# A change to a kernel

A Trainium2 kernel in Tile for eight cores. Each change is traced through the code before it is run; then its result is given, and at the end why.

## The inputs

From the reference program:

~~~python
kernel_name = 'mk_adj_preln_d2_adj_r2_d45499'
_drawn_inputs = setup_float32
def setup_float32(seed: int=0):
    np.random.seed(seed)
    _w = jnp.asarray
    def _rec_inputs():
        import jax
        import jax.numpy as jnp
        _gk = jax.random.key(0)
        x = -8.776e-05 + 1 * jax.random.normal(jax.random.fold_in(_gk, 1), (10000, 128), jnp.float32)
        _a = jax.random.bernoulli(jax.random.fold_in(_gk, 2), 0.0016, (10000, 10000))
        _a = jnp.logical_or(_a, jnp.eye(10000, dtype=bool))
        _af = _a.astype(jnp.float32)
        _af = _af * jax.random.uniform(jax.random.fold_in(_gk, 3), (10000, 10000), jnp.float32, 0.05, 1)
        adj = _af
        return (x, adj)
    x, adj = _rec_inputs()
    def _L0_gnn_setup():
        import jax, jax.numpy as jnp
        import numpy as np
        N_USER = 10000
        N_ITEM = 10000
        HID = 128
        key = jax.random.key(0)
        k1, k2, k3, k4, k5, k6, k7 = jax.random.split(key, 7)
        scale = 1.0 / np.sqrt(HID)
        return {'user_feat': jax.random.normal(k1, (N_USER, HID), dtype=jnp.float32), 'item_feat': jax.random.normal(k2, (N_ITEM, HID), dtype=jnp.float32), 'adj': jax.random.uniform(k3, (N_USER, N_ITEM), dtype=jnp.float32), 'W_item': jax.random.uniform(k4, (HID, HID), dtype=jnp.float32, minval=-scale, maxval=scale), 'b_item': jax.random.uniform(k5, (HID,), dtype=jnp.float32, minval=-scale, maxval=scale), 'W_user': jax.random.uniform(k6, (HID, HID), dtype=jnp.float32, minval=-scale, maxval=scale), 'b_user': jax.random.uniform(k7, (HID,), dtype=jnp.float32, minval=-scale, maxval=scale)}
    _L0_gnn_all = _L0_gnn_setup()
    _L0_gnn_in = {k: v for k, v in _L0_gnn_all.items() if k in ('item_feat', 'W_item', 'b_item', 'W_user', 'b_user')}
    del _L0_gnn_all
    def _L1_gnn_setup():
        import jax, jax.numpy as jnp
        import numpy as np
        key = jax.random.key(0)
        k1, k2, k3, k4 = jax.random.split(key, 4)
        N, F_in, F_out = (4096, 128, 128)
        x = jax.random.normal(k1, (N, F_in), dtype=jnp.float32)
        adj = jax.random.uniform(k2, (N, N), dtype=jnp.float32)
        lim = 1.0 / np.sqrt(F_in)
        W = jax.random.uniform(k3, (F_out, F_in), dtype=jnp.float32, minval=-lim, maxval=lim)
        b = jax.random.uniform(k4, (F_out,), dtype=jnp.float32, minval=-lim, maxval=lim)
        return {'x': x, 'adj': adj, 'W': W, 'b': b}
    _L1_gnn_all = _L1_gnn_setup()
    _L1_gnn_in = {k: v for k, v in _L1_gnn_all.items() if k in ('W', 'b')}
    del _L1_gnn_all
    return {'x': x, 'adj': adj, 'L0_gnn_item_feat': _L0_gnn_in['item_feat'], 'L0_gnn_W_item': _L0_gnn_in['W_item'], 'L0_gnn_b_item': _L0_gnn_in['b_item'], 'L0_gnn_W_user': _L0_gnn_in['W_user'], 'L0_gnn_b_user': _L0_gnn_in['b_user'], 'L1_gnn_W': _L1_gnn_in['W'], 'L1_gnn_b': _L1_gnn_in['b']}
def setup_float32(seed=0):
    import zlib
    import numpy as np
    out = dict(_drawn_inputs(seed))
    spreads = {}
    factors = {}
    for name, (base, spread) in spreads.items():
        noise = np.random.default_rng([zlib.crc32(name.encode()), seed]).standard_normal(out[name].shape)
        drawn = base * np.exp(spread * noise) if base else spread * noise
        out[name] = jnp.asarray(drawn.astype(out[name].dtype))
    for name, factor in factors.items():
        out[name] = (out[name] * factor).astype(out[name].dtype)
    return out
def setup_inputs():
    return {k: jnp.asarray(v).astype(jnp.bfloat16) for k, v in setup_float32(0).items()}
~~~

## The kernel

This version passes the check below.

~~~python
import contextlib
from concourse import mybir
from concourse.kernels.custom_comms.operand import get_peer_info
from concourse.libnrt import PhysicalAddress, logical_to_physical_core_id
from concourse.masks import make_identity
BF16 = mybir.dt.bfloat16
F32 = mybir.dt.float32
U32 = mybir.dt.uint32
ACT = mybir.ActivationFunctionType
ALU = mybir.AluOpType
F = 128
RP = 1250
G = 10
NROW = [128] * 9 + [98]
NK = [8] * 9 + [7]
EPS = 1e-5
GROUPS = [list(range(8))]
BANKS = [[0, 1, 2, 3], [4, 5, 6, 7], [8, 9]]
SEQ = [9, 0, 1, 2, 3, 4, 5, 6, 7, 8]
ORDER = [9, 0, 4, 1, 5, 2, 6, 3, 8, 7]
CHUNKS = [(0, 1), (2, 3), (4,), (5, 6), (7, 8), (9,)]
N_BIG = 23
EARLY = [0, 9, 9, 9, 9, 9, 12, 16, 99, 0]
AHEAD = [0, 4, 4, 4, 4, 4, 0, 0, 10, 0]
FILL = [0] + [1] * 9
MID = [5, 2, 4, 6, 6, 5, 6, 5, 0, 5]
SUMS = 4
LOOPS = 3
FREE = 7
HOLD = [0, 0, 1, 6, 5, 7, 6, 6, 99, 0]
BEFORE = 17
LAG = [1] * 10
SURE = [9] + [1] * 9
N_SMALL = 14
IN_FLIGHT = 5
def input_shard_spec():
    rows = ("core_a", "core_b", "hbm")
    return {"x": (rows, None), "adj": (rows, None)}
def to_rank0(arm):
    chip = arm.logical - arm.logical % 8
    def core(rank):
        return PhysicalAddress.from_phys(logical_to_physical_core_id(chip + rank, arm.node_id_4), node_id=arm.pa.node_id)
    peers = sum(bin(get_peer_info(core(r), core(0)).peer_dma_mask).count("1") for r in range(1, 8))
    return arm.logical % 8, get_peer_info(arm.pa, core(0)), peers
def kernel(tc, ins, outs):
    nc = tc.nc
    x, adj, item = ins["x"], ins["adj"], ins["L0_gnn_item_feat"]
    ov = outs[0].rearrange("(r n) f -> r n f", r=8)
    mine = [nc.dram_tensor(f"mine{g}", [16, NK[g] * F], BF16) for g in range(G)]
    land = [nc.dram_tensor(f"land{g}", [7, n, F], BF16) for g, n in enumerate(NROW)]
    with (
        tc.sbuf_pool(name="const", bufs=1) as cp,
        tc.sbuf_pool(name="adjb", bufs=N_BIG) as apb,
        tc.sbuf_pool(name="adjs", bufs=N_SMALL) as aps,
        tc.sbuf_pool(name="stage", bufs=3) as sp,
        tc.sbuf_pool(name="work", bufs=2) as wp,
        tc.psum_pool(name="acc0", bufs=2) as pa0,
        tc.psum_pool(name="acc1", bufs=1) as pa1,
        tc.psum_pool(name="psm", bufs=1) as psm,
    ):
        sup = cp.tile([128, 79, F], BF16, name="sup")
        itm = cp.tile([128, 79, F + 2], BF16, name="itm")
        with contextlib.ExitStack() as es:
            es.enter_context(tc.manual_schedule())
            flight = []
            def load(g, h):
                t = sp.tile([128, 4, 2, 640], BF16, name="stg")
                lo, w = 640 * h, 640 - 30 * h
                base = 128 * g
                n = NROW[g]
                full = n // 32
                if n < 128:
                    nc.vector.memset(t[:, 3, :, :].bitcast(U32), 0)
                av = adj[base:base + 32 * full, :].rearrange("(b r) (q s c) -> q r b s c", b=full, q=4, s=2)
                for q in range(4):
                    for z in range(2):
                        d = nc.sync.dma_start(out=t[32 * q:32 * q + 32, 0:full, z, 0:w], in_=av[q][:, :, z, lo:lo + w])
                        flight.append(d.ins)
                        if g != SEQ[0] and len(flight) > IN_FLIGHT:
                            tc.add_manual_dep(
                                d.ins, flight[-1 - IN_FLIGHT].name,
                                mybir.DependencyInfo(mybir.DependencyClass.Sync, mybir.DependencyReason.DATA),
                                reason="loads in flight")
                if n < 128:
                    few = t[:, 3, :, :].rearrange("(q r) s w -> r q s w", q=4)
                    aw = adj[base + 96:base + n, :].rearrange("r (q s c) -> r q s c", q=4, s=2)
                    for r in range(n - 96):
                        nc.gpsimd.dma_start(out=few[r][:, :, 0:w], in_=aw[r][:, :, lo:lo + w])
                return t
            def new_tiles():
                return [(apb if len(c) > 1 else aps).tile([128, 4 * len(c), 128], U32,
                                                          name="adjB" if len(c) > 1 else "adjS") for c in CHUNKS]
            def flip(t, tiles, j, b, n):
                m = 32 * b
                c = CHUNKS[j]
                off = 64 * c[0] - 320 * (j // 3)
                u = t[:, b:b + n, :, :].bitcast(U32)
                if j in (2, 5):
                    w = 4 if j == 2 else 3
                    nc.vector.transpose(
                        tiles[j][:, 0:w, m:m + 32 * n].rearrange("p t (b m) -> p b t m", b=n),
                        u[:, :, :, off:off + 16 * w].rearrange("p b s (c t) -> p b t s c", t=w))
                    if j == 5:
                        nc.vector.transpose(
                            tiles[5][:, 3, :].bitcast(BF16)[:, m:m + 32 * n].rearrange("p (b m) -> p b m", b=n),
                            t[:, b:b + n, :, 594:610])
                else:
                    for i in range(n):
                        nc.vector.transpose(
                            tiles[j][:, :, m + 32 * i:m + 32 * i + 32],
                            u[:, i, :, off:off + 128].rearrange("p s (g c t) -> p g t s c", g=2, c=16, t=4))
            def lhs(tiles, k):
                if k == 78:
                    return tiles[5][:, 3, :].bitcast(BF16)[:, 0:128]
                c, i = k // 8, k % 8
                j = next(j for j, cc_ in enumerate(CHUNKS) if c in cc_)
                b = 4 * (c - CHUNKS[j][0]) + i // 2
                return tiles[j][:, b, :].bitcast(BF16).rearrange("p (m e) -> p m e", e=2)[:, :, i % 2]
            def slots(cols):
                return [k for c in cols for k in range(8 * c, 8 * c + NK[c])]
            adjT = {}
            iv = item.rearrange("(r o) f -> r o f", r=8)
            def load_item(g, eng):
                k = 8 if g < 9 else 6
                eng.dma_start(
                    out=sup[:, 8 * g:8 * g + k, :],
                    in_=iv[:, 128 * g:128 * g + 16 * k, :].rearrange("r (c k) f -> r c (k f)", k=k))
            xt = cp.tile([128, G, F], BF16, name="xt")
            nc.gpsimd.memset(xt[:, 9, :], 0.0)
            xs = cp.tile([128, G, F], F32, name="xs")
            pairs = xs[:, 0:4, :].bitcast(BF16)
            sel = xs[:, 4:6, :].rearrange("p a f -> p (a f)").bitcast(BF16).rearrange(
                "p (h e j i) -> p h e j i", h=2, e=2, i=2)
            nc.vector.memset(xs[:, 4:6, :], 0.0)
            nc.scalar.dma_start(out=pairs, in_=x[0:1024, :].rearrange("(a q e) f -> q a (e f)", q=128, e=2))
            nc.scalar.dma_start(out=xt[:, 8, :], in_=x[1024:1152, :])
            nc.scalar.dma_start(out=xt[0:98, 9, :], in_=x[1152:1250, :])
            st0 = [load(SEQ[0], 0)]
            ident = cp.tile([128, 128], BF16, name="ident")
            make_identity(nc, ident[:])
            ones = cp.tile([128, 128], BF16, name="ones")
            nc.gpsimd.memset(ones[:], 1.0 / 128)
            epst = cp.tile([128, 1], F32, name="epst")
            nc.gpsimd.memset(epst[:], EPS)
            root = cp.tile([128, 1], F32, name="root")
            nc.scalar.activation(root[:], epst[:], ACT.Sqrt, bias=epst[:])
            wld, bias, rows = {}, {}, {}
            def load_w(wn, spare):
                wld[wn] = wp.tile([128, 128], BF16, name=spare)
                nc.gpsimd.dma_start(out=wld[wn][:], in_=ins[wn][:, :])
            def load_b(bn, spare):
                t = wp.tile([128, F], BF16, name=spare)
                nc.gpsimd.dma_start(out=t[0:1, :], in_=ins[bn].rearrange("(o f) -> o f", o=1)[:, :])
                rows[bn] = t
            for wn, spare in (("L0_gnn_W_user", "ag"), ("L0_gnn_W_item", "agT"), ("L1_gnn_W", "dg")):
                load_w(wn, spare)
            for bn, spare in (("L0_gnn_b_user", "hr"), ("L0_gnn_b_item", "sd"), ("L1_gnn_b", "hT")):
                load_b(bn, spare)
            for g in range(5):
                load_item(g, nc.sync)
            st0.append(load(SEQ[0], 1))
            for g in range(5, G):
                load_item(g, nc.sync)
            nc.sync.dma_start(out=sup[:, 78, :], in_=iv[:, 1234:1250, :])
            zero = cp.tile([128, 512], BF16, name="zero")
            nc.gpsimd.memset(zero[:], 0.0)
            nc.gpsimd.dma_start(out=mine[9][0:14, 6 * F:7 * F], in_=zero[0:14, 0:F])
            def transposed(src, dst):
                pt = psm.tile([128, 128], BF16, name="ptr")
                nc.tensor.transpose(pt[:], src, ident[:])
                nc.scalar.copy(dst, pt[:])
            for e in range(2):
                nc.vector.tensor_copy(sel[:, :, e, :, e], ident[:].rearrange("p (h j) -> p h j", h=2))
            for i in range(2):
                px = psm.tile([128, 4, F], F32, name="ps")
                for j in range(4):
                    a, h = divmod(4 * i + j, 2)
                    for e in range(2):
                        nc.tensor.matmul(px[:, j, :], sel[:, h, e, :, :].rearrange("p j i -> p (j i)"),
                                         pairs[:, a, e * F:(e + 1) * F], start=(e == 0), stop=(e == 1))
                nc.scalar.copy(xt[:, 4 * i:4 * i + 4, :], px[:])
            wT = {}
            for wn in wld:
                wT[wn] = cp.tile([128, 128], BF16, name=f"T{wn}")
                transposed(wld[wn][:], wT[wn][:])
            acc1 = [pa1.tile([128, len(b), F], F32, name=f"accb{i}") for i, b in enumerate(BANKS)]
            slot = {g: (acc1[i], j) for i, b in enumerate(BANKS) for j, g in enumerate(b)}
            for i, b in enumerate(BANKS):
                nc.tensor.matmul(acc1[i][:].rearrange("p j f -> p (j f)"), zero[:, 0:128], zero[:, 0:128 * len(b)],
                                 start=True, stop=True, skip_group_check=True)
            nc.vector.memset(itm[:, 0:78, F:F + 2], 1.0)
            tiles = new_tiles()
            adjT[SEQ[0]] = tiles
            def copy_item(g, copy=nc.vector.tensor_copy):
                k = 8 if g < 9 else 6
                copy(itm[:, 8 * g:8 * g + k, 0:F], sup[:, 8 * g:8 * g + k, :])
            mv0 = cp.tile([128, G, 2], F32, name="mv0")
            rs0 = cp.tile([128, G], F32, name="rs0")
            nm0 = cp.tile([128, G], F32, name="nm0")
            def stats(lo, hi):
                for g in range(lo, hi):
                    st = wp.tile([128, 6], F32, name="bst")
                    nc.vector.bn_stats(st[:], xt[:, g, :])
                    nc.vector.bn_aggr(mv0[:, g, :], st[:])
            def roots(lo, hi):
                nc.scalar.activation(rs0[:, lo:hi], mv0[:, lo:hi, 1], ACT.Sqrt, bias=epst[:])
            def scales(lo, hi):
                nc.vector.reciprocal(rs0[:, lo:hi], rs0[:, lo:hi])
                nc.vector.scalar_tensor_tensor(nm0[:, lo:hi], mv0[:, lo:hi, 0], -1.0, rs0[:, lo:hi],
                                               ALU.mult, ALU.mult)
            first = ((8, G), (0, 4))
            for lo, hi in first:
                stats(lo, hi)
                roots(lo, hi)
            pb = psm.tile([128, 4, F], F32, name="ps")
            for i, bn in enumerate(rows):
                bias[bn] = cp.tile([128, F], BF16, name=f"B{bn}")
                nc.tensor.matmul(pb[:, i, :], ones[0:1, :], rows[bn][0:1, :], start=True, stop=True)
                nc.scalar.activation(bias[bn][:], pb[:, i, :], ACT.Copy, scale=128.0)
            def flips(g, halves):
                return [(flip, (halves[j // 3], adjT[g], j, b, 4 if j in (2, 5) else 1))
                        for j in range(6) for b in ((0,) if j in (2, 5) else range(4))]
            fl = flips(SEQ[0], st0)
            def take(seq, n):
                for _ in range(min(n, len(seq))):
                    f, a = seq.pop(0)
                    f(*a)
            valid = cp.tile([128, 1], F32, name="valid")
            nc.vector.tensor_reduce(valid[:], ident[:].rearrange("p (a b) -> p a b", b=16)[:, :, 14:16],
                                    mybir.AxisListType.XY, ALU.add)
            nc.vector.tensor_copy(itm[:, 78, F:F + 1], valid[:])
            take(fl, 4)
            for lo, hi in first:
                scales(lo, hi)
            copy_item(0)
            take(fl, 4)
            copy_item(1)
            take(fl, 1)
            for g in range(2, 5):
                copy_item(g)
            take(fl, 9)
            copy_item(8)
            copy_item(9)
            nc.vector.tensor_scalar(itm[:, 78, 0:F], sup[:, 78, :], valid[:], None, ALU.mult)
            def layer0_mm(g, acc, cols):
                for k in slots(cols):
                    nc.tensor.matmul(acc[:], lhs(adjT[g], k), itm[:, k, 0:F + 1], start=(k == 0), stop=(k == 78))
            done = set()
            def layer1(r, c):
                bank, j = slot[r]
                done.add((r, c))
                for k in slots([c]):
                    if r == 9:
                        nc.tensor.matmul(bank[:, j, 0:98], sup[:, k, :], lhs(adjT[r], k)[:, 0:98],
                                         start=False, stop=(k == 78), skip_group_check=True)
                    else:
                        nc.tensor.matmul(bank[:, j, :], lhs(adjT[r], k), sup[:, k, :],
                                         start=False, stop=(k == 78), skip_group_check=True)
            dis = cp.tile([128, G], F32, name="dis")
            def warm(n):
                for _ in range(n):
                    nc.tensor.matmul(acc1[1][:].rearrange("p j f -> p (j f)"), zero[:, 0:128], zero[:, :],
                                     start=False, stop=False, skip_group_check=True)
            user = cp.tile([128, G, F], BF16, name="user")
            def user_act(lo, hi):
                for g in range(lo, hi):
                    nc.scalar.activation(user[:, g, :], xt[:, g, :], ACT.Relu, bias=nm0[:, g:g + 1], scale=rs0[:, g:g + 1])
            def user_t(lo, hi):
                pt = psm.tile([128, 4, 128], BF16, name="ptr")
                for i in range(hi - lo):
                    nc.tensor.transpose(pt[:, i, :], user[:, lo + i, :], ident[:])
                t = wp.tile([128, 4, 128], BF16, name="hTu", bufs=1)
                nc.scalar.copy(t[:, 0:hi - lo, :], pt[:, 0:hi - lo, :])
                return t
            def user_mm(t, lo, hi):
                pu = psm.tile([128, 4, F], F32, name="py")
                for i in range(hi - lo):
                    nc.tensor.matmul(pu[:, i, :], ones[:], bias["L0_gnn_b_user"][:], start=True, stop=False)
                    nc.tensor.matmul(pu[:, i, :], t[:, i, :], wT["L0_gnn_W_user"][:], start=False, stop=True)
                nc.scalar.copy(user[:, lo:hi, :], pu[:, 0:hi - lo, :])
            user_act(8, G)
            warm(6)
            ut = user_t(8, G)
            user_act(0, 4)
            for g in range(5, 8):
                copy_item(g, nc.scalar.copy)
            acc = pa0.tile([128, F + 1], F32, name="acc")
            layer0_mm(SEQ[0], acc, range(5))
            user_mm(ut, 8, G)
            layer0_mm(SEQ[0], acc, range(5, G))
            def self_loop(step, g, sd):
                if step < LOOPS:
                    bank, j = slot[g]
                    if g == 9:
                        nc.tensor.matmul(bank[:, j, 0:98], sd[:], ident[:, 0:98],
                                         start=False, stop=False, skip_group_check=True)
                    else:
                        nc.tensor.matmul(bank[:, j, :], ident[:], sd[:], start=False, stop=False, skip_group_check=True)
                    return
                nc.vector.scalar_tensor_tensor(xs[:, g, :], sd[:], dis[:, g:g + 1], xs[:, g, :], ALU.mult, ALU.add)
            pend = []
            def scratch():
                t = wp.tile([128, 4, 128], BF16, name="hTu", bufs=1)
                return t[:, :, :].rearrange("p a b -> p (a b)")[:, 0:2 * F].bitcast(F32)
            exchange = contextlib.ExitStack()
            cc = exchange.enter_context(tc.collective(replica_groups=GROUPS, shared_outs=[sup[:]], sems=G))
            last = None
            for step, g in enumerate(SEQ):
                fl = []
                if step > 0:
                    acc = nxt
                if step + 1 < G:
                    nxt = pa0.tile([128, F + 1], F32, name="acc")
                if step + 1 < G:
                    after = SEQ[step + 1]
                    s0, s1 = last or (load(after, 0), load(after, 1))
                    adjT[after] = new_tiles()
                    fl = flips(after, (s0, s1))
                todo = [(layer1, (r, c)) for c in SEQ for r in SEQ
                        if (r, c) not in done and max(SEQ.index(r), SEQ.index(c) + LAG[step]) <= step]
                if step == 9:
                    todo = sorted(todo, key=lambda p: (p[1][1] == SEQ[8], ORDER.index(p[1][0])))[0:BEFORE]
                sure = [p for p in todo if SEQ.index(p[1][1]) + SURE[step] <= step]
                todo = [p for p in todo if p not in sure]
                ag = wp.tile([128, F], BF16, name="ag")
                nc.scalar.copy(ag[:], acc[:, 0:F])
                rsum = wp.tile([128, 1], F32, name="rsum")
                nc.scalar.copy(rsum[:], acc[:, F:F + 1])
                if step < SUMS:
                    dg = wp.tile([128, 128], BF16, name="dg")
                    nc.scalar.activation(dg[:], ident[:], ACT.Copy, scale=rsum[:])
                if step == 7:
                    last = (load(SEQ[9], 0), load(SEQ[9], 1))
                take(sure, FILL[step])
                agT = wp.tile([128, 128], BF16, name="agT")
                transposed(ag[:], agT[:])
                take(sure, FILL[step] if step != 2 else 0)
                py = psm.tile([128, F], F32, name="py")
                nc.tensor.matmul(py[:], agT[:], wT["L0_gnn_W_item"][:], start=True, stop=(step >= SUMS))
                if step < SUMS:
                    nc.tensor.matmul(py[:], dg[:], bias["L0_gnn_b_item"][:], start=False, stop=False)
                    nc.tensor.matmul(py[:], ident[:], user[:, g, :], start=False, stop=True)
                take(sure, FILL[step] if not 2 <= step <= 4 else 0)
                take(fl, EARLY[step])
                take(pend, 1)
                if step == 0:
                    stats(4, 8)
                x1 = xs[:, g, :]
                if step < SUMS:
                    nc.vector.scalar_tensor_tensor(x1, py[:], 0.0, xt[:, g, :], ALU.max, ALU.add)
                else:
                    sides = scratch()
                    nc.vector.scalar_tensor_tensor(sides, bias["L0_gnn_b_item"][:], rsum[:], user[:, g, :],
                                                   ALU.mult, ALU.add)
                    nc.vector.tensor_tensor(sides, sides, py[:], ALU.add)
                    nc.vector.scalar_tensor_tensor(x1, sides, 0.0, xt[:, g, :], ALU.max, ALU.add)
                isz = wp.tile([128, 1], F32, name="isz")
                nc.vector.tensor_scalar(isz[:], rsum[:], -1.0, None, ALU.is_equal)
                st = wp.tile([128, 6], F32, name="bst")
                nc.vector.bn_stats(st[:], x1)
                sq = wp.tile([128, 2], F32, name="sq")
                nc.vector.scalar_tensor_tensor(sq[:, 0:1], rsum[:], 1.0, isz[:], ALU.add, ALU.add)
                mv = wp.tile([128, 2], F32, name="bmv")
                nc.vector.bn_aggr(mv[:], st[:])
                nc.vector.tensor_scalar(sq[:, 1:2], mv[:, 1:2], EPS, None, ALU.add)
                rt = wp.tile([128, 2], F32, name="rt")
                nc.scalar.activation(rt[:], sq[:], ACT.Sqrt)
                take(fl, 1)
                ri = wp.tile([128, 2], F32, name="ri")
                nc.vector.reciprocal(ri[:], rt[:])
                nm = wp.tile([128, 1], F32, name="nm")
                nc.vector.scalar_tensor_tensor(nm[:], mv[:, 0:1], -1.0, ri[:, 1:2], ALU.mult, ALU.mult)
                nc.vector.scalar_tensor_tensor(dis[:, g:g + 1], isz[:], 0.0, ri[:, 0:1], ALU.is_equal, ALU.mult)
                if step >= FREE:
                    db = scratch()
                    nc.vector.tensor_scalar(db, bias["L1_gnn_b"][:], dis[:, g:g + 1], None, ALU.mult)
                hr = wp.tile([128, F], BF16, name="hr")
                nc.scalar.activation(hr[:], x1, ACT.Relu, bias=nm[:], scale=ri[:, 1:2])
                if step == 0:
                    roots(4, 8)
                    scales(4, 8)
                if step > 4:
                    take(sure, min(MID[step], len(sure) - 1))
                if step == 0:
                    ut = user_t(0, 4)
                    warm(6)
                if step + 1 < G:
                    layer0_mm(after, nxt, range(AHEAD[step]))
                if step <= 4:
                    take(sure, min(MID[step], len(sure) - 1))
                hT = wp.tile([128, 128], BF16, name="hT")
                transposed(hr[:], hT[:])
                ahead = AHEAD[step]
                if step == 1:
                    layer0_mm(after, nxt, [ahead])
                    ahead += 1
                else:
                    take(sure, FILL[step])
                ps = psm.tile([128, F], F32, name="ps")
                if step < FREE:
                    nc.tensor.matmul(ps[:], ones[:], bias["L1_gnn_b"][:], start=True, stop=False)
                nc.tensor.matmul(ps[:], hT[:], wT["L1_gnn_W"][:], start=(step >= FREE), stop=True)
                sd = wp.tile([128, F], BF16, name="sd")
                if step >= FREE:
                    nc.vector.scalar_tensor_tensor(sd[:], ps[:], dis[:, g:g + 1], db, ALU.mult, ALU.add)
                else:
                    nc.scalar.activation(sd[:], ps[:], ACT.Copy, scale=dis[:, g:g + 1])
                if g < 9:
                    nc.gpsimd.dma_start(out=mine[g][:, :].rearrange("c (k f) -> (c k) f", k=8), in_=sd[:])
                else:
                    nc.gpsimd.dma_start(out=mine[g][:, 0:6 * F].rearrange("c (k f) -> c k f", k=6), in_=sd[0:96, :])
                    nc.gpsimd.dma_start(out=mine[g][14:16, 6 * F:7 * F], in_=sd[96:98, :])
                dst = sup[:, 8 * g:8 * g + NK[g], :].rearrange("p k f -> p (k f)")
                inc = cc.remote_dma_broadcast_einops(dst, mine[g][:, :], remote_sem=cc.sems[g],
                                                     repeat="R c f -> S (R c) f")
                cc.wait_inc(cc.sems[g], inc, acquire=[dst])
                if step == 0:
                    user_act(4, 8)
                take(fl, 99)
                pend = [(self_loop, (step, g, sd))]
                todo = sure + todo
                n = max(0, len(todo) - HOLD[step])
                rest = [[c for c in cols if c >= ahead] for cols in CHUNKS]
                rest = [cols for cols in rest if cols] if step + 1 < G else []
                for i, cols in enumerate(rest):
                    take(todo, n * (i + 1) // len(rest) - n * i // len(rest))
                    layer0_mm(after, nxt, cols)
                    if step == 0 and i == 0:
                        user_mm(ut, 0, 4)
                    if step == 0 and i == 1:
                        ut = user_t(4, 8)
                    if step == 0 and i == 3:
                        user_mm(ut, 4, 8)
                if not rest:
                    take(todo, n)
            take(pend, 1)
            exchange.close()
            co = es.enter_context(tc.collective(replica_groups=GROUPS, shared_outs=[t[:, :, :] for t in land],
                                                sems=G, stream="out"))
            def finish(r, rows):
                n = NROW[r]
                nc.vector.scalar_tensor_tensor(xt[0:n, r, :], rows, dis[0:n, r:r + 1], xs[0:n, r, :], ALU.mult, ALU.add)
                ship(r, n)
            def finish_turned(r, t):
                pt = psm.tile([128, 128], BF16, name="ptr")
                nc.tensor.transpose(pt[0:98, :], t[:, 0:98], ident[:])
                finish(r, pt[0:98, :])
            def ship(r, n):
                nc.scalar.dma_start(out=ov[0, 128 * r:128 * r + n, :], in_=xt[0:n, r, :])
                for arm in tc.SwitchCoreId([mybir.EngineType.Pool, mybir.EngineType.SP]):
                    rank, to, peers = to_rank0(arm)
                    if rank == 0:
                        if r == ORDER[0]:
                            co.wait_entry_barrier(synchronizes=[])
                        co.wait_inc(co.sems[r], peers, acquire=[land[r][:, :, :]])
                        nc.sync.dma_start(out=ov[1:8, 128 * r:128 * r + n, :], in_=land[r][:, :, :])
                    else:
                        co.remote_dma(land[r][rank - 1, :, :], xt[0:n, r, :], remote_sem=co.sems[r], pid=to.peer_pid,
                                      routing_id=to.peer_routing_id, dma_engine_mask=to.peer_dma_mask)
            late = None
            for r in ORDER:
                bank, j = slot[r]
                for c in range(G):
                    if (r, c) not in done:
                        layer1(r, c)
                        if late:
                            finish_turned(*late)
                            late = None
                if r == 9:
                    t = wp.tile([128, 128], BF16, name="agT")
                    nc.scalar.copy(t[:, 0:98], bank[:, j, 0:98])
                    late = (r, t)
                else:
                    finish(r, bank[0:NROW[r], j, :])
~~~

## The check

Each version is built for the chip and then run in the instruction-level simulator with its race detector on. The run must end, and the outputs must be finite and agree with the reference within bounds. A version can fail by a data race, a semaphore race, a deadlock, NaN or inf, wrong values, a read of memory that it has not written, or a refusal by the build. The simulator fills memory that was never written with NaN and refuses most reads of bytes that still belong to an earlier tile. Tile gives a tile its slot at its first write; tiles of one tag take their slots in the order in which the code first writes them, while other ready work may be reordered; a deadlock over slots is found when the kernel is built. The race detector takes semaphore waits and drains, with what follows from them, as order. Queue order serves between TensorE's matmuls and transposes, except in the row-tile case below; on another engine it does not order a compute instruction's write after an earlier compute instruction's read, whatever the distance. It also counts as data races, when nothing orders them, two engines on one PSUM bank and 32-partition quadrant, reads included; two matmuls from different row tiles of one tiling mode into one bank and quadrant; and two Pool instructions in which different Q7 cores both read or both write the same 16 partitions, the cores being counted from each operand's start partition. A wait on an engine's compute instruction covers its earlier compute instructions. Most reads of SBUF or PSUM bytes last written under another tensor's name are refused, padding included.

## Change 1, to the kernel above

~~~diff
--- before.py
+++ after.py
@@ -238,6 +238,7 @@
             take(fl, 1)
             for g in range(2, 5):
                 copy_item(g)
+            stats(4, 8)
             take(fl, 9)
             copy_item(8)
             copy_item(9)
@@ -282,6 +283,8 @@
             warm(6)
             ut = user_t(8, G)
             user_act(0, 4)
+            roots(4, 8)
+            scales(4, 8)
             for g in range(5, 8):
                 copy_item(g, nc.scalar.copy)
             acc = pa0.tile([128, F + 1], F32, name="acc")
@@ -343,8 +346,15 @@
                 take(sure, FILL[step] if not 2 <= step <= 4 else 0)
                 take(fl, EARLY[step])
                 take(pend, 1)
-                if step == 0:
-                    stats(4, 8)
+                isz = wp.tile([128, 1], F32, name="isz")
+                sq = wp.tile([128, 2], F32, name="sq")
+                def zero_degree():
+                    nc.vector.tensor_scalar(isz[:], rsum[:], -1.0, None, ALU.is_equal)
+                def degree():
+                    nc.vector.scalar_tensor_tensor(sq[:, 0:1], rsum[:], 1.0, isz[:], ALU.add, ALU.add)
+                if step < SUMS:
+                    zero_degree()
+                    degree()
                 x1 = xs[:, g, :]
                 if step < SUMS:
                     nc.vector.scalar_tensor_tensor(x1, py[:], 0.0, xt[:, g, :], ALU.max, ALU.add)
@@ -354,12 +364,12 @@
                                                    ALU.mult, ALU.add)
                     nc.vector.tensor_tensor(sides, sides, py[:], ALU.add)
                     nc.vector.scalar_tensor_tensor(x1, sides, 0.0, xt[:, g, :], ALU.max, ALU.add)
-                isz = wp.tile([128, 1], F32, name="isz")
-                nc.vector.tensor_scalar(isz[:], rsum[:], -1.0, None, ALU.is_equal)
+                if step >= SUMS:
+                    zero_degree()
                 st = wp.tile([128, 6], F32, name="bst")
                 nc.vector.bn_stats(st[:], x1)
-                sq = wp.tile([128, 2], F32, name="sq")
-                nc.vector.scalar_tensor_tensor(sq[:, 0:1], rsum[:], 1.0, isz[:], ALU.add, ALU.add)
+                if step >= SUMS:
+                    degree()
                 mv = wp.tile([128, 2], F32, name="bmv")
                 nc.vector.bn_aggr(mv[:], st[:])
                 nc.vector.tensor_scalar(sq[:, 1:2], mv[:, 1:2], EPS, None, ALU.add)
@@ -376,9 +386,6 @@
                     nc.vector.tensor_scalar(db, bias["L1_gnn_b"][:], dis[:, g:g + 1], None, ALU.mult)
                 hr = wp.tile([128, F], BF16, name="hr")
                 nc.scalar.activation(hr[:], x1, ACT.Relu, bias=nm[:], scale=ri[:, 1:2])
-                if step == 0:
-                    roots(4, 8)
-                    scales(4, 8)
                 if step > 4:
                     take(sure, min(MID[step], len(sure) - 1))
                 if step == 0:
~~~

### Trace

1. The hunks in order.
 - Hunk 1 adds `stats(4, 8)` after `copy_item(2..4)`. It reads `xt[:, 4:8, :]`, writes `mv0[:, 4:8, :]` and takes four tiles of tag `bst` (two slots), all on VectorE.
 - Hunk 2 adds `roots(4, 8)` (ScalarE) and `scales(4, 8)` (VectorE) after `user_act(0, 4)`, touching `rs0[:, 4:8]` and `nm0[:, 4:8]`.
 - Hunk 3 removes the step-0 `stats(4, 8)`, moves the `tile()` calls of `isz` and `sq` up, defines `zero_degree` and `degree`, and calls both before `x1` when `step < 4`.
 - Hunk 4 replaces the inline `isz` and `sq[:, 0:1]` writes by calls for `step >= 4`.
 - Hunk 5 removes the step-0 `roots` and `scales`.
 No PSUM tile, semaphore, shape or DMA is altered.

2. Hunk 1, source of the reads. Is `xt[:, 4:8, :]` written before the new call? The loop `for i in range(2)` ends with `nc.scalar.copy(xt[:, 4 * i:4 * i + 4, :], px[:])`. Trip i=1 covers groups 4 to 7 and is coded well above. Those bytes come from selection matmuls over `pairs`, which need `sel`, filled by VectorE copies coded earlier still. So VectorE waits on ScalarE, which waits on TensorE, which waits on earlier VectorE work and on the `pairs` load. That chain has no cycle, and `stats(0, 4)` already crossed the same chain for trip i=0.

3. Hunk 1, slots of `bst`. The first writes now run groups 8, 9, 0, 1, 2, 3, 4, 5, 6, 7, then step 0. With two slots, group 4 takes group 2's slot, group 5 group 3's, and so on. Each earlier tile's only reader is its own `bn_aggr`, coded directly before the next group's `bn_stats`, on VectorE. A slot request therefore waits only on VectorE work already queued ahead. Step 0 takes group 6's slot, long finished. No slot cycle arises.

4. Hunk 1, the bytes written. `mv0[:, 4:8, :]` belongs to `mv0`, whose columns 8:10 and 0:4 were written earlier by the same function. The readers of those other columns, `roots(8, 10)`, `roots(0, 4)` and the first `scales`, touch disjoint bytes. The VectorE neighbours, `copy_item(4)` before and the flips after, use `itm`, `sup`, the stage tiles and the `adjT` tiles. Nothing overlaps.

5. Hunk 2, `roots(4, 8)`. It reads `mv0[:, 4:8, 1]`, written by hunk 1's `bn_aggr` on VectorE, and `epst`, set by GpSimd long before. It is the first write of `rs0[:, 4:8]`. The preceding ScalarE work, `user_act(0, 4)`, reads `rs0[:, 0:4]` and `nm0[:, 0:4]`, different columns. The wait from VectorE to ScalarE is one that Tile derives from the tile accesses.

6. Hunk 2, `scales(4, 8)`. Does VectorE now block on something that itself needs later VectorE work? `reciprocal(rs0[:, 4:8])` waits on ScalarE's Sqrt. In front of that Sqrt, ScalarE has `user_act(8, 10)`, the `hTu` copy of `user_t(8, 10)` and `user_act(0, 4)`. The copy waits on two transposes, which follow `warm(6)` on TensorE. Those need `zero`, `user[:, 8:10]`, `ident`, the `acc1` banks and the `ptr` slot. The `ptr` slot was last used by the weight transposes, evacuated by ScalarE earlier in its queue. The first `scales` calls, needed by both `user_act` calls, sit on VectorE ahead of the new reciprocal. The flips of group 9 are ahead of it as well and wait only on the `st0` loads. Nothing in this set waits on VectorE work after the new reciprocal.

7. Can layer 0 of group 9 be held up in a loop? `layer0_mm(SEQ[0], acc, ...)` reads the flipped tiles and `itm`. Chunks 0 to 4 and 8, 9 of `itm` come from VectorE before the new reciprocal. Chunks 5 to 7 come from `copy_item(g, nc.scalar.copy)`, after the new Sqrt on ScalarE. The Sqrt needs only `mv0` and `epst`, so those copies follow without VectorE's reciprocal. No cycle.

8. The consumer of the scales. `user_act(4, 8)` stays in step 0 after the broadcast and reads `nm0` and `rs0` for groups 4 to 7. Hunk 5 removes the later writers, but hunk 2 places `scales(4, 8)` earlier in code, so both operands hold final values. Hunk 3 deletes the old statistics and hunk 5 the old roots and scales, so nothing is inverted twice: `reciprocal` runs in place exactly once per column.

9. Hunk 3, name binding. `isz` and `sq` are created before the functions are called, and `rsum` is set earlier in the same trip. The closures look names up when called, and every call is in the trip that defines them. For step 3, `step < 4` calls both early and the later branches are false. For step 4 the early branch is skipped and both calls run in the old places. For step 9 likewise. Each step writes each column exactly once.

10. Hunk 3, read before write of `sq`. `rt` reads both columns through `nc.scalar.activation(rt[:], sq[:], ACT.Sqrt)`. Column 0 comes from `degree`, and column 1 from `tensor_scalar(sq[:, 1:2], ...)`, coded just before. Both precede `rt` for every step. `isz` is written by `zero_degree` directly before `degree` reads it. That is a back-to-back VectorE read after write. The Trainium skill's VectorE page warns that the engine's drain does not make such a pair safe without a semaphore; Tile derives the wait for such a pair from the tile accesses, and this pair is a plain tile dependency.

11. Hunk 3, slot reuse at the earlier place. Two slots per tag mean step 2 reuses step 0's. The last reader of `isz` at step 0 is the `dis` instruction on VectorE. `sd` of step 0 on ScalarE reads `dis[:, g:g + 1]`, so it follows that read. `rsum` of step 2 is copied on ScalarE after the `sd` of steps 0 and 1, and `zero_degree` of step 2 waits for that `rsum`. So the rewrite is ordered behind the read. For `sq`, the last reader is `rt` on ScalarE, and VectorE's `ri` of step 0 already waited for it. For `rsum`, step 2's copy overwrites a slot read by step 0's `degree`; `rt` of step 0 needed that result and precedes the copy on ScalarE.

12. Hunk 3, waiting for `rsum` before `x1`. The copy of `rsum` is ahead of the `agT` evacuation that produces `py`, so VectorE meets it sooner than `py`. At steps 0 to 3 no new wait can outlast the one already needed by `x1`. The order with `take(pend, 1)` is harmless: the pending self loop for these steps is a TensorE matmul.

13. Operand legality. The moved instructions keep their operands, all in SBUF and all starting at partition 0, so the different-quadrant hazard does not apply. The values are the same expressions as before: Sqrt of the variance plus `EPS`, its reciprocal, the degree plus one plus `isz`.

14. Weighing. No fault was found. The riskiest new access is the early `reciprocal` and `nm0` write for groups 4 to 7. It closes by `roots(4, 8)` directly before it in code, fed by `stats(4, 8)` after the `xt` copy of trip i=1, with nothing in front of that Sqrt depending on later VectorE work. The forecast is that the version passes; what is left is a slot or ordering effect the printed lines do not show.

Verdict before the run: it passes the check (chance of passing: 92 in 100).

### Result

The version passed the check.

## Why change 1 passed

A near version read memory that it had not written, or went out of bounds:

~~~text
concourse.bass_interp.WorkerFailure: Worker process crashed during simulation: 1 (exit code 1), 2 (exit code 1), 3 (exit code 1), 4 (exit code 1), 5 (exit code 1), 6 (exit code 1), 7 (exit code 1), 8 (exit code 1)
Worker 1 raised RuntimeError: Attempt to read data for sbuf tensor rs0_238 (id: 33) accessed memory that's uninitialized
(The other workers' errors are in this exception's `raised`, and on stderr.)
~~~

From that version to this one:

~~~diff
--- before.py
+++ after.py
@@ -241,5 +241,4 @@
             stats(4, 8)
             take(fl, 9)
-            scales(4, 8)
             copy_item(8)
             copy_item(9)
@@ -286,4 +285,5 @@
             user_act(0, 4)
             roots(4, 8)
+            scales(4, 8)
             for g in range(5, 8):
                 copy_item(g, nc.scalar.copy)
@@ -348,7 +348,12 @@
                 take(pend, 1)
                 isz = wp.tile([128, 1], F32, name="isz")
-                nc.vector.tensor_scalar(isz[:], rsum[:], -1.0, None, ALU.is_equal)
                 sq = wp.tile([128, 2], F32, name="sq")
-                nc.vector.scalar_tensor_tensor(sq[:, 0:1], rsum[:], 1.0, isz[:], ALU.add, ALU.add)
+                def zero_degree():
+                    nc.vector.tensor_scalar(isz[:], rsum[:], -1.0, None, ALU.is_equal)
+                def degree():
+                    nc.vector.scalar_tensor_tensor(sq[:, 0:1], rsum[:], 1.0, isz[:], ALU.add, ALU.add)
+                if step < SUMS:
+                    zero_degree()
+                    degree()
                 x1 = xs[:, g, :]
                 if step < SUMS:
@@ -360,6 +365,10 @@
                     nc.vector.tensor_tensor(sides, sides, py[:], ALU.add)
                     nc.vector.scalar_tensor_tensor(x1, sides, 0.0, xt[:, g, :], ALU.max, ALU.add)
+                if step >= SUMS:
+                    zero_degree()
                 st = wp.tile([128, 6], F32, name="bst")
                 nc.vector.bn_stats(st[:], x1)
+                if step >= SUMS:
+                    degree()
                 mv = wp.tile([128, 2], F32, name="bmv")
                 nc.vector.bn_aggr(mv[:], st[:])
~~~

The change moves the statistics, roots and scales of groups 4 to 7 out of step 0 (`user_act(4, 8)`, which applies them, stays there), and it could most easily have broken in the order of three calls. `stats(4, 8)` writes `mv0`. `roots(4, 8)` is the first writer of `rs0[:, 4:8]`. `scales(4, 8)` reads those columns through `nc.vector.reciprocal(rs0[:, lo:hi], rs0[:, lo:hi])`.

This version codes `scales(4, 8)` directly after `roots(4, 8)`, so the reciprocal has a Sqrt result to depend on. Tile derives dependencies from accesses as the code traces them. A reader coded before its writer has nothing to wait for.

The near version shows this. There `scales(4, 8)` stood after `take(fl, 9)`, while `roots(4, 8)` was coded further down, after `user_act(0, 4)`. Its run stopped with "sbuf tensor rs0_238 (id: 33) accessed memory that's uninitialized". The message names the tensor but no columns or instruction. The reader is that reciprocal on columns 4 to 7: `first` covers only groups 8 to 9 and 0 to 3, and every other read of `rs0` is coded after the write of its columns. The call's move below `roots` is the difference that bears on `rs0`.

The code and the message decide the case. The simulator's pass does not settle a chip run (not run).

The trace in hindsight. The forecast was right. Steps 5, 8 and 14 decided it: `roots(4, 8)` makes the first write of `rs0[:, 4:8]`, and `scales(4, 8)` follows it before `user_act(4, 8)` reads. The near version's message confirms that this order was the real risk.

Step 3 has one false phrase: each `bn_aggr` is "coded directly before the next group's bn_stats". Group 9's is followed by `roots(8, 10)`, and group 3's, among other work, by `roots(0, 4)`, 9 of the 18 flips, both first `scales` calls and five `copy_item` calls before group 4's `bn_stats`. The slot argument survives, because that `bn_aggr` is still earlier VectorE work. Step 10's "directly before" and "back-to-back" hold only for steps 0 to 3: from step 4 on, `nc.vector.bn_stats(st[:], x1)` stands between `zero_degree()` and `degree()`. Its conclusion survives, because the pair is a tile dependency either way.

The result settles step 6's doubt about VectorE waiting for the new Sqrt: no deadlock was found. No step rested on left-out lines.

To carry over. When a statistics, root and scale chain is moved earlier in Tile, check for each column range that the first writer is coded before the in-place reader. In straight code, Tile does not by itself make a reader wait for a write coded after it.
